# A change to a kernel

A Trainium2 kernel in raw Bass. Each change is traced through the code before it is run; then its result is given, and at the end why.

## The inputs

The reference program's inputs, by name, type and shape:

~~~text
x: float32 [8, 256, 512]
ctx_2048: float32 [8, 256, 512]
L0_xattn_Wq: float32 [256, 256]
L0_xattn_bq: float32 [256]
L0_xattn_Wk: float32 [256, 256]
L0_xattn_bk: float32 [256]
L0_xattn_Wv: float32 [256, 256]
L0_xattn_bv: float32 [256]
L0_xattn_Wo: float32 [256, 256]
L0_xattn_bo: float32 [256]
L0_ffn_rms_weight: float32 [512]
L0_ffn_router_w: float32 [512, 8]
L0_ffn_w_gate: float32 [8, 512, 256]
L0_ffn_w_up: float32 [8, 512, 256]
L0_ffn_w_down: float32 [8, 256, 512]
L0_ffn_sw_gate: float32 [512, 256]
L0_ffn_sw_up: float32 [512, 256]
L0_ffn_sw_down: float32 [256, 512]
~~~

## The kernel

This version passes the check below. Parts that the changes do not touch are left out, as marked.

~~~python
from contextlib import ExitStack
import concourse.bass as bass
from concourse import mybir
ALU = mybir.AluOpType
ACT = mybir.ActivationFunctionType
BF16 = mybir.dt.bfloat16
F32 = mybir.dt.float32
I32 = mybir.dt.int32
AX_X = mybir.AxisListType.X
P = 128
B, C, T = 8, 256, 512
HEADS, KCH = 16, 16
SCALE = float(KCH) ** -0.5
HALVES = 2 * B
HH = 8
CT = C // P
TT = T // P
GH = 4
UNITS = HH * TT
STEPS = UNITS // GH
LEAD = 16
MAXBUF = 4
PARTS = 3
Q_PART = (0, 0, 0, 1, 1, 2)
K_PART = (0, 1, 2, 0, 1, 0)
SROWS = KCH * len(Q_PART)
NBUF = 4
LN_EPS, RMS_EPS = 1e-5, 1e-6
E, F, D = 8, 256, T
FT, DT = F // P, D // P
NTILE = B * C // P
TOPK = 2
BLOCKS = NTILE * TOPK + E - 1
GT = 4
def xattn_ffn_kernel(nc, x, ctxt, wq, bq, wk, bk, wv, bv, wo, bo, rms_w, router_w, w_gate, w_up, w_down,
# ... lines 36 to 38 left out
    parts_dram = nc.dram_tensor("parts_dram", [NBUF, 2, PARTS, P, T], BF16, kind="Internal").ap()
    den_dram = nc.dram_tensor("den_dram", [HH, T], F32, kind="Internal").ap()
    rec_dram = nc.dram_tensor("rec_dram", [HH, T], F32, kind="Internal").ap()
    num_dram = nc.dram_tensor("num_dram", [HH // GH, GH, KCH, T], F32, kind="Internal").ap()
    blocks_in = nc.dram_tensor("blocks_in", [BLOCKS, P, D], F32, kind="Internal").ap()
    blocks_out = nc.dram_tensor("blocks_out", [BLOCKS, P, D], F32, kind="Internal").ap()
    rows_in = blocks_in.rearrange("k p d -> (k p) d")
    rows_out = blocks_out.rearrange("k p d -> (k p) d")
    out_t = out.rearrange("b (o p) t -> (b o) p t", p=P)
    rows_dram = nc.dram_tensor("rows_dram", [NBUF, PARTS, HH * TT, P], BF16, kind="Internal").ap()
    with ExitStack() as outer:
        def sem(name):
            return outer.enter_context(nc.semaphore(name))
        def sb(name, shape, dt=F32, stack=outer):
            return stack.enter_context(nc.sbuf_tensor(name, shape, dt))
        x_sb = sb("x_sb", [P, B * CT, T])
        ident = sb("ident", [P, P])
        zeros = sb("zeros", [P, D])
        stats = sb("stats", [P, B * CT, 6])
# ... lines 58 to 70 left out
        w_rt = sb("w_rt", [P, DT, E])
# ... lines 72 to 74 left out
        def asb(name, shape, dt=F32):
            return sb(name, shape, dt, attn_ctx)
        def aps(name, shape, dt=F32):
            return attn_ctx.enter_context(nc.psum_tensor(name, shape, dt))
# ... lines 79 to 150 left out
        x1_ready = sem("x1_ready")
        OUT_UNITS = (22, 23, 26, 28)
        LOOP_SLOTS = 4
        LOOPS = 3
        sp_wait_reg = [nc.sync.alloc_register(f"sp_wait{i}") for i in range(2)]
        def sync_wait(sp, *waits):
            for (_, value), reg in zip(waits, sp_wait_reg):
                if not isinstance(value, int):
                    sp.reg_mov(reg, value)
            for (sem, value), reg in zip(waits, sp_wait_reg):
                if isinstance(value, int):
                    sp.wait_ge(sem, value)
                else:
                    sp.wait_ge(zeros_ready, 1)
                    sp.wait_ge(sem, reg)
# ... lines 166 to 177 left out
        def at(per_slot, first, it):
            return first + per_slot * LOOP_SLOTS * it
        X1_START = CT + 1
        ATTN_START = 1
        LAST = CT * (B - 1)
# ... lines 183 to 202 left out
        def project_out(pe, s0, o, kt, bank, it):
            b0 = s0 // 2 - 1
            if kt == 0 and o == 0:
                pe.wait_ge(attn_ready, at(1, ATTN_START + 2 * (b0 + 1), it))
                pe.wait_ge(nm_copied, at(1, min(s0 + 2, HALVES), it))
            if kt == 0 and (not isinstance(it, int) or b0 > 0 or o > 0):
                pe.wait_ge(x1_ready, at(1, X1_START + 2 * b0 + o, it))
            mm = nc.tensor.matmul(bank, w_o[:, kt, o * P:(o + 1) * P], attn[:, b0 % 2, kt, :],
                                  start=(kt == 0), stop=(kt == CT - 1))
            if kt == CT - 1:
                mm.then_inc(y_ready, 1)
        def chained(dve, ins):
            count["step"] += 1
            ins.then_inc(dve_step, 1)
            dve.wait_ge(dve_step, count["step"])
        def row_stats(dve, lo, hi):
            for t in range(lo, hi):
                last = nc.vector.bn_stats(stats[:, t, :], x_sb[:, t, :])
            chained(dve, last)
            row_variance(dve, lo, hi)
        def row_variance(dve, lo, hi):
            for t in range(lo, hi):
                last = nc.vector.bn_aggr(mv[:, t, :], stats[:, t, :])
            chained(dve, last)
            nc.vector.tensor_scalar(rs_a[:, lo:hi], mv[:, lo:hi, 1], LN_EPS, None, ALU.add).then_inc(var_ready, 1)
# ... lines 228 to 234 left out
        def row_scale(dve, lo, hi, i):
            row_variance(dve, lo, hi)
            row_rstd(dve, lo, hi, i, rstd)
            chained(dve, nc.vector.tensor_tensor(rs_a[:, lo:hi], mv[:, lo:hi, 1], rstd[:, lo:hi], ALU.mult))
            chained(dve, nc.vector.tensor_tensor(rs_a[:, lo:hi], rs_a[:, lo:hi], rstd[:, lo:hi], ALU.mult))
            nc.vector.tensor_scalar(rs_a[:, lo:hi], rs_a[:, lo:hi], RMS_EPS, None, ALU.add).then_inc(var_ready, 1)
            row_rstd(dve, lo, hi, i + 1, rstd2)
            chained(dve, nc.vector.tensor_tensor(rstd[:, lo:hi], rstd[:, lo:hi], rstd2[:, lo:hi], ALU.mult))
        def invert(dve, n0, it):
            dve.wait_ge(den_loaded, at(16, 16 * (n0 + 1), it))
            nc.vector.reciprocal(den[:, :], den[:, :]).then_inc(den_inverted, 1)
        def divide(dve, n0, it):
            dve.wait_ge(rec_loaded, at(16, 16 * (n0 + 1), it))
            dve.wait_ge(num_loaded, at(16, 16 * (n0 + 1), it))
            half = attn[:, n0 // 2 % 2, n0 % 2, :]
            nc.vector.tensor_tensor(half, half, recip[:, :], ALU.mult).then_inc(attn_ready, 1)
        def residual(dve, s0, o, bank, it):
            b0 = s0 // 2 - 1
            dve.wait_ge(y_ready, 2 * b0 + o + 1 + 4 * it)
            t = CT * b0 + o + 2 * CT * it
            nc.vector.scalar_tensor_tensor(out=x_sb[:, t, :], in0=bank, scalar=bo_all[:, o:o + 1],
                                           in1=x_sb[:, t, :], op0=ALU.add, op1=ALU.add).then_inc(x1_ready, 1)
        def std(act, lo, hi, i):
            act.wait_ge(var_ready, i + 1)
            nc.scalar.activation(rs_b[:, lo:hi], rs_a[:, lo:hi], ACT.Sqrt).then_inc(std_ready, 1)
# ... lines 260 to 324 left out
            def _(pool):
                nc.gpsimd.memset(ident[:, :], 0.0).then_inc(ident_ready, 1)
                pool.wait_ge(ident_ready, 1)
                nc.gpsimd.affine_select(out=ident[:, :], in_=ident[:, :], compare_op=ALU.not_equal, fill=1.0,
                                        base=0, pattern=[[-1, P]], channel_multiplier=1).then_inc(ident_ready, 1)
                for b in range(2):
                    nc.gpsimd.dma_start(c_sb[:, b, :, :], c_t[b]).then_inc(c_loaded[b], 16)
                pool.wait_ge(ident_ready, 2)
                for i in range(NBUF):
                    nc.gpsimd.memset(k_stack[i][SROWS:SROWS + PARTS, :, :], 1.0).then_inc(ones_ready, 1)
                    pool.wait_ge(ones_ready, 2 * i + 1)
                    nc.gpsimd.memset(v_t[i][:, :, :, KCH:32], 1.0).then_inc(ones_ready, 1)
                    pool.wait_ge(ones_ready, 2 * i + 2)
                def split(n0, it):
                    for i in range(2):
                        pool.wait_ge(high_ready, at(2, 2 * n0 + i + 1, it))
                        nc.gpsimd.tensor_tensor(rest[:, i, :], qk32[:, i, :], parts[:, i, 0, :],
                                                ALU.subtract).then_inc(mid_rest_ready, 1)
                        pool.wait_ge(mid_ready, at(2, 2 * n0 + i + 1, it))
                        nc.gpsimd.tensor_tensor(parts[:, i, 2, :], rest[:, i, :], parts[:, i, 1, :],
                                                ALU.subtract).then_inc(low_ready, 1)
                split(0, 0)
                split(1, 0)
                split(2, 0)
                def load_c(n0, it):
                    b0 = n0 // 2
                    pool.wait_ge(v_ready, at(1, n0 - 2, it))
                    nc.gpsimd.dma_start(c_sb[:, b0 % 2, :, :], c_t[b0 + 2 * it]).then_inc(c_loaded[b0 % 2], 16)
                def clear_blocks(s0, it):
                    if s0 == 1:
                        pool.wait_ge(zeros_ready, 1)
                    for k in range(3):
                        nc.gpsimd.dma_start(blocks_in[3 * (s0 - 1) + k + 3 * LOOP_SLOTS * it], zeros[:, :]
                                     ).then_inc(zeroed, 16)
                def slot(s0, it, loop):
                    if s0 % 2 == 1 and (loop or s0 + 3 < HALVES):
                        load_c(s0 + 3, it)
                    if loop or s0 + 3 < HALVES:
                        split(s0 + 3, it)
                    if loop or 0 < s0 <= BLOCKS // 3:
                        clear_blocks(s0, it)
                slots(pool, slot, lambda *a: None)
                pool.wait_ge(zeroed, 16 * BLOCKS)
            @block.scalar
            def _(act):
                def qk_bias(n0, i, it):
                    act.wait_ge(qk_ready, at(2, 2 * n0 + i + 1, it))
                    if not (isinstance(it, int) and n0 == 0):
                        act.wait_ge(mid_rest_ready, at(2, 2 * n0 + i - 1, it))
                    nc.scalar.activation(qk32[:, i, :], proj_ps[:, :], ACT.Identity,
                                         bias=bqk[:, i, n0 % 2:n0 % 2 + 1]).then_inc(qk32_ready, 1)
                def v_copy(n0, it):
                    act.wait_ge(v_ready, at(1, n0 + 1, it))
                    if not (isinstance(it, int) and n0 < NBUF):
                        act.wait_ge(pv_done, at(STEPS, STEPS * (n0 - NBUF + 1), it))
                    nc.scalar.activation(v_t[n0 % NBUF][:, :, :, 0:KCH],
                                         proj_ps[:, :].rearrange("p (s h k) -> p s h k", s=TT, k=KCH),
                                         ACT.Copy).then_inc(vt_copied, 1)
                std(act, 0, CT, 0)
                act.wait_ge(b_loaded, 16 * 6)
                for n in range(3):
                    qk_bias(n, 0, 0)
                    qk_bias(n, 1, 0)
                    v_copy(n, 0)
                    if n == 1:
                        std(act, CT, 2 * CT, 1)
                def pv_copy(g0, it):
                    act.wait_ge(pv_done, at(STEPS, STEPS // 2 * (g0 + 1), it))
                    if g0 % 2 == 0 and g0 >= 2:
                        act.wait_ge(den_written, at(16, 16 * (g0 // 2), it))
                        act.wait_ge(num_written, at(16 * GH, 16 * GH * (g0 // 2), it))
                    nc.scalar.activation(pv_raw[:, g0 // 2 % 2, g0 % 2, :], pv_ps[:, :], ACT.Copy).then_inc(pv_copied, 1)
                def slot(s0, it, loop):
                    proj = loop or s0 + 3 < HALVES
                    for u in range(UNITS):
                        act.wait_ge(st_ready, at(UNITS, UNITS * s0 + u + 1, it))
                        k0 = STEPS * s0 + u // GH
                        if u % GH == 0 and (loop or k0 >= 2):
                            act.wait_ge(pv_done, at(STEPS, k0 - 1, it))
                        nc.scalar.activation(probs[:, k0 % 2, u % GH, :], st_ps[:, u % 2, :],
                                             ACT.Exp, scale=SCALE).then_inc(exp_done, 1)
                        if u == 2 and (loop or s0 > 0):
                            pv_copy(2 * s0 - 1, it)
                        if u == 18:
                            pv_copy(2 * s0, it)
                        if not loop and s0 == 0 and u == 24:
                            std(act, 2 * CT, B * CT, 2)
                        if s0 == HALVES - 1 and u in (4, 8):
                            std(act, 0, LAST, 3 + u // 8)
                        if proj and u in (3, 9):
                            qk_bias(s0 + 3, u // 9, it)
                        if proj and u == 16:
                            v_copy(s0 + 3, it)
                slots(act, slot, lambda s0, it, loop: pv_copy(2 * s0 - 1, it))
# ... lines 419 to 539 left out
                def tail(s0, it, loop):
                    pv(STEPS * s0 - 1, it)
# ... lines 542 to 557 left out
                def mid(n0, i, it):
                    dve.wait_ge(mid_rest_ready, at(2, 2 * n0 + i + 1, it))
                    nc.vector.tensor_copy(parts[:, i, 1, :], rest[:, i, :]).then_inc(mid_ready, 1)
# ... lines 561 to 617 left out
                def row_stats_of(s0, o, it):
                    t = CT * (s0 // 2 - 1) + o + 2 * CT * it
                    dve.wait_ge(x1_ready, X1_START + 2 * (s0 // 2 - 1) + o + 1 + 4 * it)
                    nc.vector.bn_stats(stats[:, bass.ds(t, 1), :], x_sb[:, bass.ds(t, 1), :]).then_inc(stats_ready, 1)
# ... lines 622 to 659 left out
        token_ctx = ExitStack()
        def tsb(name, shape, dt=F32):
            return sb(name, shape, dt, token_ctx)
        def tps(name, shape, dt=F32):
            return token_ctx.enter_context(nc.psum_tensor(name, shape, dt))
        w_gu = tsb("w_gu", [P, E, DT, 2 * F])
        GROUPS = NTILE // GT
        PER = E // GROUPS
        ht_dn = tsb("ht_dn", [P, GROUPS, DT * GT * P])
        w_dn = ht_dn.rearrange("p g (e a d) -> p (g e) a d", e=PER, a=FT)
        h_all = tsb("h_all", [P, NTILE, D])
        silu_g = attn[:, 0, :, :]
        h_in = attn[:, 1, :, :]
        sh_act = pv_raw
# ... lines 674 to 677 left out
        NR = 8
        rt = tsb("rt", [P, NR, NTILE, E])
        small = tsb("small", [P, 16, NTILE])
# ... lines 681 to 688 left out
        before = tsb("before", [P, P], BF16)
        ones_bf = tsb("ones_bf", [P, P], BF16)
        tr_ps = tps("tr_ps", [P, 2, D])
        lg_ps = tps("lg_ps", [P, NTILE, E])
# ... lines 693 to 708 left out
        cnt_ready = sem("cnt_ready")
        slots_ready = sem("slots_ready")
        blocks_ready = sem("blocks_ready")
        scattered = sem("scattered")
        shgu_ready = sem("shgu_ready")
        shsilu_done = sem("shsilu_done")
        shact_ready = sem("shact_ready")
        shdn_ready = sem("shdn_ready")
        shared_added = sem("shared_added")
# ... lines 718 to 722 left out
        act_ready = sem("act_ready")
        act_turned = sem("act_turned")
        actT_ready = sem("actT_ready")
        dn_ready = sem("dn_ready")
        y_copied = sem("y_copied")
        y_stored = [sem(f"y_stored{i}") for i in range(2)]
        GOT = NTILE // 2
        got = [[sem(f"got{c}_{i}") for i in range(GOT)] for c in range(TOPK)]
        mixed = sem("mixed")
        out_stored = sem("out_stored")
        def pairs(eng, step, n):
            rounds = (n - 4) // 2
            for t in range(3):
                step(t, 0)
            with eng.Fori(0, rounds) as it:
                step(3, it)
                step(4, it)
            for t in range(3 + 2 * rounds, n):
                step(t, 0)
        def inner(k0, lag, it):
            return k0 >= lag or not isinstance(it, int)
        with nc.Block() as block:
            @block.sync
            def _(sp):
                denominators(sp, HALVES - 1, 0)
                for e in range(E):
                    for w, at_col in ((w_gate, 0), (w_up, F)):
                        sp.dma_start(w_gu[:, e, :, at_col:at_col + F], w[e].rearrange("(a p) f -> p a f", p=P)
                                     ).then_inc(wgu_loaded, 16)
                def load_down(g):
                    sync_wait(sp, (shgu_ready, FT * (g + 1)))
                    for e in range(PER * g, PER * (g + 1)):
                        sp.dma_start(w_dn[:, e, :, :], w_down[e].rearrange("(a p) d -> p a d", p=P)).then_inc(wdn_loaded, 16)
                def load(k0, it):
                    src = blocks_in[k0 + 2 * it]
                    if inner(k0, 2, it):
                        sync_wait(sp, (in_turned, k0 - 1 + 2 * it))
                    sp.dma_start(h_in[:, k0 % 2, :], src).then_inc(in_loaded[k0 % 2], 16)
                for g in range(GROUPS - 1):
                    load_down(g)
                sync_wait(sp, (scattered, 16 * TOPK * NTILE))
                sync_wait(sp, (y_ready, CT * B))
                load(0, 0)
                load(1, 0)
                load_down(GROUPS - 1)
                with sp.Fori(0, (BLOCKS - 3) // 2) as it:
                    for k0 in range(2):
                        load(k0 + 2, it)
                load(BLOCKS - 1, 0)
                for t in range(NTILE):
                    sync_wait(sp, (mixed, t + 1))
                    sp.dma_start(out_t[t], x_sb[:, t, :]).then_inc(out_stored, 16)
                sync_wait(sp, (out_stored, 16 * NTILE))
            @block.gpsimd
            def _(pool):
                nc.gpsimd.iota(iota_i[:, :], [[1, 64]], base=0, channel_multiplier=0).then_inc(const_ready, 1)
                nc.gpsimd.memset(ones_bf[:, :], 1.0).then_inc(const_ready, 1)
                pool.wait_ge(const_ready, 2)
                nc.gpsimd.affine_select(out=before[:, :], in_=ones_bf[:, :], compare_op=ALU.is_ge, fill=0.0,
                                        base=-1, pattern=[[1, P]], channel_multiplier=-1).then_inc(const_ready, 1)
                pool.wait_ge(h_ready, NTILE)
                pool.wait_ge(slots_ready, 1)
                for t in range(NTILE):
                    for c in range(TOPK):
                        nc.gpsimd.indirect_dma_start(
                            rows_in, bass.IndirectOffsetOnAxis(ap=slot_i[:, c, t:t + 1], axis=0),
                            h_all[:, t, :], None).then_inc(scattered, 16)
                for i in range(2):
                    pool.wait_ge(y_stored[i], 16 * ((BLOCKS + 1 - i) // 2))
                pool.wait_ge(scattered, 16 * TOPK * NTILE)
                for t in range(NTILE):
                    if t >= GOT:
                        pool.wait_ge(mixed, t - GOT + 1)
                    for c in range(TOPK):
                        nc.gpsimd.indirect_dma_start(
                            h_all[:, TOPK * (t % GOT) + c, :], None, rows_out,
                            bass.IndirectOffsetOnAxis(ap=slot_i[:, c, t:t + 1], axis=0)).then_inc(got[c][t % GOT], 16)
            @block.scalar
            def _(act):
                def turn_h(t):
                    act.wait_ge(h_turned, t + 1)
                    dst = ht_dn[:, t // GT, :].rearrange("p (a s) -> p a s", a=DT)[:, :, t % GT * P:(t % GT + 1) * P]
                    nc.scalar.activation(dst, tr_ps[:, t % 2, :].rearrange("p (a t) -> p a t", a=DT),
                                         ACT.Copy).then_inc(ht_ready, 1)
                def silu(j):
                    act.wait_ge(shgu_ready, j + 1)
                    if j >= 2:
                        act.wait_ge(shact_ready, j - 1)
                    nc.scalar.activation(silu_g[:, j % 2, :], big_ps[:, 2 * (j % 2), :], ACT.Silu).then_inc(shsilu_done, 1)
                for t in range(10):
                    turn_h(t)
                silu(0)
                for t in range(10, LAST):
                    turn_h(t)
                silu(1)
                silu(2)
                std(act, LAST, NTILE, 5)
                std(act, LAST, NTILE, 6)
                for t in range(LAST, NTILE):
                    turn_h(t)
                silu(3)
                act.wait_ge(gap_ready, 1)
                nc.scalar.activation(small[:, 3, :], small[:, 2, :], ACT.Exp).then_inc(egap_ready, 1)
                for j in range(4, FT * GROUPS):
                    silu(j)
                def turn_in(k0, it):
                    act.wait_ge(in_turned, k0 + 1 + 2 * it)
                    if inner(k0, 2, it):
                        act.wait_ge(gu_ready, k0 - 1 + 2 * it)
                    nc.scalar.activation(h_t[:, k0 % 2, :, :], tr_ps[:, k0 % 2, :].rearrange("p (a t) -> p a t", a=DT),
                                         ACT.Copy).then_inc(inT_ready, 1)
                def y_copy(k0, it):
                    act.wait_ge(dn_ready, k0 + 1 + 2 * it)
                    if inner(k0, 2, it):
                        act.wait_ge(y_stored[k0 % 2], 16 * (k0 // 2) + 16 * it)
                    nc.scalar.activation(y_sb[:, k0 % 2, :], y_ps[:, k0 % 2, :], ACT.Copy).then_inc(y_copied, 1)
                    act.wait_ge(y_copied, k0 + 1 + 2 * it)
                    act.dma_start(blocks_out[k0 + 2 * it], y_sb[:, k0 % 2, :]).then_inc(y_stored[k0 % 2], 16)
                turn_in(0, 0)
                def step(k0, it):
                    act.wait_ge(gu_ready, k0 + 1 + 2 * it)
                    if k0 >= 1:
                        act.wait_ge(act_ready, k0 + 2 * it)
                    else:
                        act.wait_ge(shact_ready, FT * GROUPS)
                    nc.scalar.activation(silu_g[:, 0, 0:F], gu_ps[:, 0:F], ACT.Silu).then_inc(silu_done, 1)
                    if k0 + 1 < BLOCKS:
                        turn_in(k0 + 1, it)
                    if k0 >= 1:
                        y_copy(k0 - 1, it)
                pairs(act, step, BLOCKS)
                y_copy(BLOCKS - 1, 0)
            @block.tensor
            def _(pe):
                def logits(t):
                    pe.wait_ge(ht_ready, t + 1)
                    for a in range(DT):
                        at_a = a * GT * P + t % GT * P
                        mm = nc.tensor.matmul(lg_ps[:, t, :], ht_dn[:, t // GT, at_a:at_a + P], w_rt[:, a, :],
                                              start=(a == 0), stop=(a == DT - 1))
                    mm.then_inc(lg_ready, 1)
                def turn_h(t):
                    pe.wait_ge(h_ready, t + 1)
                    if t >= LAST:
                        pe.wait_ge(x1_ready, X1_START + CT * B - NTILE + t + 1)
                    elif t >= 2:
                        pe.wait_ge(ht_ready, t - 1)
                    for a in range(DT):
                        mm = nc.tensor.transpose(tr_ps[:, t % 2, a * P:(a + 1) * P], h_all[:, t, a * P:(a + 1) * P],
                                                 ident[:, :])
                    mm.then_inc(h_turned, 1)
                def shared_gates(j):
                    g, c = j // FT, j % FT
                    pe.wait_ge(ht_ready, GT * (g + 1))
                    if j >= 2:
                        pe.wait_ge(shact_ready, j - 1)
                    for i in range(2):
                        for a in range(DT):
                            mm = nc.tensor.matmul(big_ps[:, 2 * (j % 2) + i, :], sh_gu[:, a, i * F + c * P:i * F + (c + 1) * P],
                                                  ht_dn[:, g, a * GT * P:(a + 1) * GT * P],
                                                  start=(a == 0), stop=(a == DT - 1))
                    mm.then_inc(shgu_ready, 1)
                def shared_down(g):
                    for t in range(GT * g, GT * (g + 1)):
                        pe.wait_ge(shact_ready, FT * (g + 1))
                        if t < 2:
                            pe.wait_ge(ht_ready, NTILE - 1 + t)
                        else:
                            pe.wait_ge(shared_added, t - 1)
                        for c in range(FT):
                            mm = nc.tensor.matmul(tr_ps[:, t % 2, :], sh_act[:, g % 2, c, t % GT * P:(t % GT + 1) * P],
                                                  sh_dn[:, c, :], start=(c == 0), stop=(c == FT - 1))
                        mm.then_inc(shdn_ready, 1)
                def out_last(o):
                    pe.wait_ge(ht_ready, LAST - 1 + o)
                    for kt in range(CT):
                        project_out(pe, HALVES, o, kt, tr_ps[:, o, :], 0)
                pe.wait_ge(shared_loaded, 16 * 5)
                for t in range(10):
                    turn_h(t)
                    if t >= 1:
                        logits(t - 1)
                    if t == 5:
                        shared_gates(0)
                for t in range(10, LAST):
                    turn_h(t)
                    logits(t - 1)
                logits(LAST - 1)
                shared_gates(1)
                out_last(0)
                shared_gates(2)
                out_last(1)
                shared_gates(3)
                for t in range(LAST, NTILE):
                    turn_h(t)
                for t in range(LAST, NTILE):
                    logits(t)
                shared_down(0)
                pe.wait_ge(chosen_ready, 1)
                pe.wait_ge(const_ready, 3)
                nc.tensor.matmul(cnt_ps[:, 0, :, :], before[:, :], chosen[:, :, :], start=True, stop=True)
                nc.tensor.matmul(cnt_ps[:, 1, :, :], ones_bf[:, :], chosen[:, :, :], start=True, stop=True,
                                 ).then_inc(cnt_ready, 1)
                shared_gates(4)
                shared_gates(5)
                shared_down(1)
                shared_gates(6)
                shared_gates(7)
                shared_down(2)
                shared_down(3)
                def turn_in(k0, it):
                    pe.wait_ge(in_loaded[k0 % 2], 16 * (k0 // 2 + 1) + 16 * it)
                    if inner(k0, 2, it):
                        pe.wait_ge(inT_ready, k0 - 1 + 2 * it)
                    else:
                        pe.wait_ge(shared_added, NTILE - 1 + k0)
                    for a in range(DT):
                        mm = nc.tensor.transpose(tr_ps[:, k0 % 2, a * P:(a + 1) * P], h_in[:, k0 % 2, a * P:(a + 1) * P],
                                                 ident[:, :])
                    mm.then_inc(in_turned, 1)
                def down(k0, expert, it):
                    pe.wait_ge(actT_ready, k0 + 1 + 2 * it)
                    if inner(k0, 2, it):
                        pe.wait_ge(y_copied, k0 - 1 + 2 * it)
                    for a in range(FT):
                        mm = nc.tensor.matmul(y_ps[:, k0 % 2, :], act_t[:, a, :], w_dn[:, bass.ds(expert, 1), a, :],
                                              start=(a == 0), stop=(a == FT - 1))
                    mm.then_inc(dn_ready, 1)
                def turn_act(k0, it):
                    pe.wait_ge(act_ready, k0 + 1 + 2 * it)
                    if k0 >= 1:
                        pe.wait_ge(actT_ready, k0 + 2 * it)
                    for a in range(FT):
                        mm = nc.tensor.transpose(at_ps[:, a, :], act_gu[:, a * P:(a + 1) * P], ident[:, :])
                    mm.then_inc(act_turned, 1)
                expert_reg = [pe.alloc_register(f"expert_reg{i}") for i in range(2)]
                def load_expert(k0, it):
                    pe.reg_load(expert_reg[k0 % 2], blk_i[0:1, bass.ds(k0 + 2 * it, 1)])
                def expert_of(k0):
                    return pe.snap(expert_reg[k0 % 2], min_val=0, max_val=E - 1)
                pe.wait_ge(blocks_ready, 1)
                pe.wait_ge(shact_ready, FT * GROUPS)
                load_expert(0, 0)
                turn_in(0, 0)
                pe.wait_ge(wgu_loaded, 16 * 2 * E)
# ... lines 968 to 983 left out
                pairs(pe, step, BLOCKS)
                turn_act(BLOCKS - 1, 0)
                down(BLOCKS - 1, expert_of(BLOCKS - 1), 0)
            @block.vector
            def _(dve):
                V = nc.vector
                def make_h(t):
                    V.scalar_tensor_tensor(out=h_all[:, t, :], in0=x_sb[:, t, :], scalar=mv[:, t, 0:1], in1=rms_bc[:, :],
                                           op0=ALU.subtract, op1=ALU.mult).then_inc(h_part, 1)
                    dve.wait_ge(h_part, t + 1)
                    V.tensor_scalar(h_all[:, t, :], h_all[:, t, :], rstd[:, t:t + 1], None, ALU.mult).then_inc(h_ready, 1)
                def shared_act(j):
                    g, c = j // FT, j % FT
                    dve.wait_ge(shsilu_done, j + 1)
                    if g >= 2:
                        dve.wait_ge(shdn_ready, GT * (g - 1))
                    V.tensor_tensor(sh_act[:, g % 2, c, :], silu_g[:, j % 2, :], big_ps[:, 2 * (j % 2) + 1, :],
                                    ALU.mult).then_inc(shact_ready, 1)
                def shared_add(g):
                    for t in range(GT * g, GT * (g + 1)):
                        dve.wait_ge(shdn_ready, t + 1)
                        V.tensor_tensor(x_sb[:, t, :], x_sb[:, t, :], tr_ps[:, t % 2, :], ALU.add).then_inc(shared_added, 1)
                dve.wait_ge(shared_loaded, 16 * 5)
                for t in range(8):
                    make_h(t)
                invert(dve, HALVES - 1, 0)
                for t in range(8, 11):
                    make_h(t)
                dve.wait_ge(num_written, 16 * GH * HALVES)
                shared_act(0)
                for t in range(11, LAST):
                    make_h(t)
                divide(dve, HALVES - 1, 0)
                shared_act(1)
                residual(dve, HALVES, 0, tr_ps[:, 0, :], 0)
                dve.wait_ge(const_ready, 3)
                chained(dve, V.tensor_copy(iota[:, :], iota_i[:, :]))
                chained(dve, V.tensor_scalar(rank[:, :], iota[:, 0:E], -1.0, float(E), ALU.mult, ALU.add))
                dve.wait_ge(x1_ready, X1_START + NTILE - 1)
                V.bn_stats(stats[:, LAST, :], x_sb[:, LAST, :])
                shared_act(2)
                residual(dve, HALVES, 1, tr_ps[:, 1, :], 0)
                dve.wait_ge(x1_ready, X1_START + NTILE)
                chained(dve, V.bn_stats(stats[:, LAST + 1, :], x_sb[:, LAST + 1, :]))
                row_scale(dve, LAST, NTILE, 5)
                for t in range(LAST, NTILE):
                    make_h(t)
                shared_act(3)
                def by_expert(ap):
                    return ap.rearrange("p (t o) -> p t o", o=1).broadcast_to([P, NTILE, E])
                def by_tile(ap):
                    return ap.rearrange("p (o e) -> p o e", o=1).broadcast_to([P, NTILE, E])
                def pick(dst, logit, top):
                    chained(dve, V.tensor_reduce(top, logit, AX_X, ALU.max))
                    chained(dve, V.tensor_tensor(dst, logit, by_expert(top), ALU.is_equal))
                    chained(dve, V.tensor_tensor(dst, dst, by_tile(rank[:, :]), ALU.mult))
                    chained(dve, V.tensor_reduce(small[:, 4, :], dst, AX_X, ALU.max))
                    chained(dve, V.tensor_tensor(dst, dst, by_expert(small[:, 4, :]), ALU.is_equal))
# ... lines 1042 to 1046 left out
                pick(M2, LG2, small[:, 1, :])
                V.tensor_tensor(chosen[:, :, :], M1, M2, ALU.add).then_inc(chosen_ready, 1)
                V.tensor_tensor(small[:, 2, :], small[:, 1, :], small[:, 0, :], ALU.subtract).then_inc(gap_ready, 1)
                shared_add(0)
                dve.wait_ge(egap_ready, 1)
                chained(dve, V.tensor_scalar(small[:, 4, :], small[:, 3, :], 1.0, None, ALU.add))
                chained(dve, V.reciprocal(small[:, 6, :], small[:, 4, :]))
# ... lines 1054 to 1081 left out
                for c, m in enumerate((M1, M2)):
                    chained(dve, V.tensor_tensor(LG, m, POS, ALU.mult))
                    chained(dve, V.tensor_reduce(small[:, 8 + c, :], LG, AX_X, ALU.add))
                V.tensor_copy(slot_i[:, :, :], small[:, 8:10, :]).then_inc(slots_ready, 1)
                shared_act(4)
                chained(dve, V.tensor_tensor(blk[:, 0:BLOCKS, 0:E - 1],
                                             iota[:, 0:BLOCKS].rearrange("p (t o) -> p t o", o=1).broadcast_to([P, BLOCKS, E - 1]),
                                             ends[:, 0:E - 1].rearrange("p (o e) -> p o e", o=1).broadcast_to([P, BLOCKS, E - 1]),
                                             ALU.is_ge))
                chained(dve, V.tensor_reduce(blk_e[:, 0:BLOCKS], blk[:, 0:BLOCKS, 0:E - 1], AX_X, ALU.add))
                V.tensor_copy(blk_i[:, 0:BLOCKS], blk_e[:, 0:BLOCKS]).then_inc(blocks_ready, 1)
                shared_act(5)
                shared_add(1)
                shared_act(6)
                shared_act(7)
                shared_add(2)
                shared_add(3)
                def turn_copy(k0, it):
                    dve.wait_ge(act_turned, k0 + 1 + 2 * it)
                    if k0 >= 1:
                        dve.wait_ge(dn_ready, k0 + 2 * it)
                    V.tensor_copy(act_t[:, :, :], at_ps[:, :, :]).then_inc(actT_ready, 1)
                def step(k0, it):
                    if k0 >= 1:
                        turn_copy(k0 - 1, it)
                    dve.wait_ge(silu_done, k0 + 1 + 2 * it)
                    if k0 >= 1:
                        dve.wait_ge(act_turned, k0 + 2 * it)
                    V.tensor_tensor(act_gu[:, :], silu_g[:, 0, 0:F], gu_ps[:, F:2 * F], ALU.mult).then_inc(act_ready, 1)
                pairs(dve, step, BLOCKS)
                turn_copy(BLOCKS - 1, 0)
                for t in range(NTILE):
                    for c in range(TOPK):
                        dve.wait_ge(got[c][t % GOT], 16 * (t // GOT + 1))
                        mix = V.scalar_tensor_tensor(out=x_sb[:, t, :], in0=h_all[:, TOPK * (t % GOT) + c, :],
                                                     scalar=small[:, 6 + c, t:t + 1], in1=x_sb[:, t, :],
                                                     op0=ALU.mult, op1=ALU.add)
                        if c == 0:
                            chained(dve, mix)
                        else:
                            mix.then_inc(mixed, 1)
        token_ctx.close()
_INS = [n for n in (
    'x', 'ctx_2048', 'L0_xattn_Wq', 'L0_xattn_bq', 'L0_xattn_Wk', 'L0_xattn_bk', 'L0_xattn_Wv', 'L0_xattn_bv',
    'L0_xattn_Wo', 'L0_xattn_bo', 'L0_ffn_rms_weight', 'L0_ffn_router_w', 'L0_ffn_w_gate', 'L0_ffn_w_up',
    'L0_ffn_w_down', 'L0_ffn_sw_gate', 'L0_ffn_sw_up', 'L0_ffn_sw_down')]
def kernel(**inputs):
# ... lines 1129 to 1133 left out
    for name in _INS:
        a = np.ascontiguousarray(inputs[name])
        arrays[f"in_{name}"] = a
        args.append(nc.dram_tensor(f"in_{name}", a.shape, mybir.dt.from_np(a.dtype), kind="ExternalInput").ap())
    args.append(nc.dram_tensor("out_0", (B, C, T), F32, kind="ExternalOutput").ap())
# ... lines 1139 to 1142 left out
~~~

## The check

Each version is built for the chip and then run in the instruction-level simulator with its race detector on. The run must end, and the outputs must be finite and agree with the reference within bounds. A version can fail by a data race, a semaphore race, a deadlock, NaN or inf, wrong values, a read of memory that it has not written, or a refusal by the build. The simulator fills memory that was never written with NaN and refuses most reads of bytes that still belong to an earlier tile.

## Change 1, to the kernel above

~~~diff
--- before.py
+++ after.py
@@ -664,10 +664,14 @@
             return token_ctx.enter_context(nc.psum_tensor(name, shape, dt))
         w_gu = tsb("w_gu", [P, E, DT, 2 * F])
         GROUPS = NTILE // GT
+        GLEN = DT * GT * P
         PER = E // GROUPS
-        ht_dn = tsb("ht_dn", [P, GROUPS, DT * GT * P])
-        w_dn = ht_dn.rearrange("p g (e a d) -> p (g e) a d", e=PER, a=FT)
-        h_all = tsb("h_all", [P, NTILE, D])
+        stretch = tsb("stretch", [P, 2 * GROUPS * GLEN])
+        h_all = stretch[:, GROUPS * GLEN:].rearrange("p (t d) -> p t d", d=D)
+        w_dn = stretch[:, GLEN:(GROUPS + 1) * GLEN].rearrange("p (e a d) -> p e a d", e=E, a=FT)
+        def ht_of(g):
+            g = (g + 1) % GROUPS
+            return stretch[:, g * GLEN:(g + 1) * GLEN].rearrange("p (a s) -> p a s", a=DT)
         silu_g = attn[:, 0, :, :]
         h_in = attn[:, 1, :, :]
         sh_act = pv_raw
@@ -709,6 +713,7 @@
         cnt_ready = sem("cnt_ready")
         slots_ready = sem("slots_ready")
         blocks_ready = sem("blocks_ready")
+        scattered_first = sem("scattered_first")
         scattered = sem("scattered")
         shgu_ready = sem("shgu_ready")
         shsilu_done = sem("shsilu_done")
@@ -726,7 +731,7 @@
         dn_ready = sem("dn_ready")
         y_copied = sem("y_copied")
         y_stored = [sem(f"y_stored{i}") for i in range(2)]
-        GOT = NTILE // 2
+        GOT = (NTILE - GT) // TOPK
         got = [[sem(f"got{c}_{i}") for i in range(GOT)] for c in range(TOPK)]
         mixed = sem("mixed")
         out_stored = sem("out_stored")
@@ -750,7 +755,10 @@
                         sp.dma_start(w_gu[:, e, :, at_col:at_col + F], w[e].rearrange("(a p) f -> p a f", p=P)
                                      ).then_inc(wgu_loaded, 16)
                 def load_down(g):
-                    sync_wait(sp, (shgu_ready, FT * (g + 1)))
+                    if g < GROUPS - 1:
+                        sync_wait(sp, (shgu_ready, FT * (g + 1)))
+                    else:
+                        sync_wait(sp, (scattered_first, 16 * TOPK * GT))
                     for e in range(PER * g, PER * (g + 1)):
                         sp.dma_start(w_dn[:, e, :, :], w_down[e].rearrange("(a p) d -> p a d", p=P)).then_inc(wdn_loaded, 16)
                 def load(k0, it):
@@ -758,13 +766,12 @@
                     if inner(k0, 2, it):
                         sync_wait(sp, (in_turned, k0 - 1 + 2 * it))
                     sp.dma_start(h_in[:, k0 % 2, :], src).then_inc(in_loaded[k0 % 2], 16)
-                for g in range(GROUPS - 1):
+                for g in (0, 1, 3, 2):
                     load_down(g)
-                sync_wait(sp, (scattered, 16 * TOPK * NTILE))
                 sync_wait(sp, (y_ready, CT * B))
+                sync_wait(sp, (scattered, 16 * TOPK * (NTILE - GT)))
                 load(0, 0)
                 load(1, 0)
-                load_down(GROUPS - 1)
                 with sp.Fori(0, (BLOCKS - 3) // 2) as it:
                     for k0 in range(2):
                         load(k0 + 2, it)
@@ -786,22 +793,22 @@
                     for c in range(TOPK):
                         nc.gpsimd.indirect_dma_start(
                             rows_in, bass.IndirectOffsetOnAxis(ap=slot_i[:, c, t:t + 1], axis=0),
-                            h_all[:, t, :], None).then_inc(scattered, 16)
+                            h_all[:, t, :], None).then_inc(scattered_first if t < GT else scattered, 16)
                 for i in range(2):
                     pool.wait_ge(y_stored[i], 16 * ((BLOCKS + 1 - i) // 2))
-                pool.wait_ge(scattered, 16 * TOPK * NTILE)
+                pool.wait_ge(scattered, 16 * TOPK * (NTILE - GT))
                 for t in range(NTILE):
                     if t >= GOT:
                         pool.wait_ge(mixed, t - GOT + 1)
                     for c in range(TOPK):
                         nc.gpsimd.indirect_dma_start(
-                            h_all[:, TOPK * (t % GOT) + c, :], None, rows_out,
+                            h_all[:, GT + TOPK * (t % GOT) + c, :], None, rows_out,
                             bass.IndirectOffsetOnAxis(ap=slot_i[:, c, t:t + 1], axis=0)).then_inc(got[c][t % GOT], 16)
             @block.scalar
             def _(act):
                 def turn_h(t):
                     act.wait_ge(h_turned, t + 1)
-                    dst = ht_dn[:, t // GT, :].rearrange("p (a s) -> p a s", a=DT)[:, :, t % GT * P:(t % GT + 1) * P]
+                    dst = ht_of(t // GT)[:, :, t % GT * P:(t % GT + 1) * P]
                     nc.scalar.activation(dst, tr_ps[:, t % 2, :].rearrange("p (a t) -> p a t", a=DT),
                                          ACT.Copy).then_inc(ht_ready, 1)
                 def silu(j):
@@ -809,21 +816,20 @@
                     if j >= 2:
                         act.wait_ge(shact_ready, j - 1)
                     nc.scalar.activation(silu_g[:, j % 2, :], big_ps[:, 2 * (j % 2), :], ACT.Silu).then_inc(shsilu_done, 1)
-                for t in range(10):
+                for t in range(GT + 1):
                     turn_h(t)
                 silu(0)
-                for t in range(10, LAST):
+                for t in range(GT + 1, LAST):
                     turn_h(t)
-                silu(1)
-                silu(2)
                 std(act, LAST, NTILE, 5)
                 std(act, LAST, NTILE, 6)
+                silu(1)
                 for t in range(LAST, NTILE):
                     turn_h(t)
-                silu(3)
+                silu(2)
                 act.wait_ge(gap_ready, 1)
                 nc.scalar.activation(small[:, 3, :], small[:, 2, :], ACT.Exp).then_inc(egap_ready, 1)
-                for j in range(4, FT * GROUPS):
+                for j in range(3, FT * (GROUPS - 1)):
                     silu(j)
                 def turn_in(k0, it):
                     act.wait_ge(in_turned, k0 + 1 + 2 * it)
@@ -844,7 +850,7 @@
                     if k0 >= 1:
                         act.wait_ge(act_ready, k0 + 2 * it)
                     else:
-                        act.wait_ge(shact_ready, FT * GROUPS)
+                        act.wait_ge(shact_ready, FT * (GROUPS - 1))
                     nc.scalar.activation(silu_g[:, 0, 0:F], gu_ps[:, 0:F], ACT.Silu).then_inc(silu_done, 1)
                     if k0 + 1 < BLOCKS:
                         turn_in(k0 + 1, it)
@@ -852,13 +858,15 @@
                         y_copy(k0 - 1, it)
                 pairs(act, step, BLOCKS)
                 y_copy(BLOCKS - 1, 0)
+                act.wait_ge(act_ready, BLOCKS)
+                for j in range(FT * (GROUPS - 1), FT * GROUPS):
+                    silu(j)
             @block.tensor
             def _(pe):
                 def logits(t):
                     pe.wait_ge(ht_ready, t + 1)
                     for a in range(DT):
-                        at_a = a * GT * P + t % GT * P
-                        mm = nc.tensor.matmul(lg_ps[:, t, :], ht_dn[:, t // GT, at_a:at_a + P], w_rt[:, a, :],
+                        mm = nc.tensor.matmul(lg_ps[:, t, :], ht_of(t // GT)[:, a, t % GT * P:(t % GT + 1) * P], w_rt[:, a, :],
                                               start=(a == 0), stop=(a == DT - 1))
                     mm.then_inc(lg_ready, 1)
                 def turn_h(t):
@@ -879,7 +887,7 @@
                     for i in range(2):
                         for a in range(DT):
                             mm = nc.tensor.matmul(big_ps[:, 2 * (j % 2) + i, :], sh_gu[:, a, i * F + c * P:i * F + (c + 1) * P],
-                                                  ht_dn[:, g, a * GT * P:(a + 1) * GT * P],
+                                                  ht_of(g)[:, a, :],
                                                   start=(a == 0), stop=(a == DT - 1))
                     mm.then_inc(shgu_ready, 1)
                 def shared_down(g):
@@ -898,44 +906,38 @@
                     for kt in range(CT):
                         project_out(pe, HALVES, o, kt, tr_ps[:, o, :], 0)
                 pe.wait_ge(shared_loaded, 16 * 5)
-                for t in range(10):
+                for t in range(LAST):
                     turn_h(t)
                     if t >= 1:
                         logits(t - 1)
-                    if t == 5:
+                    if t == GT:
                         shared_gates(0)
-                for t in range(10, LAST):
-                    turn_h(t)
-                    logits(t - 1)
                 logits(LAST - 1)
+                out_last(0)
+                out_last(1)
                 shared_gates(1)
-                out_last(0)
-                shared_gates(2)
-                out_last(1)
-                shared_gates(3)
                 for t in range(LAST, NTILE):
                     turn_h(t)
                 for t in range(LAST, NTILE):
                     logits(t)
-                shared_down(0)
+                shared_gates(2)
                 pe.wait_ge(chosen_ready, 1)
                 pe.wait_ge(const_ready, 3)
                 nc.tensor.matmul(cnt_ps[:, 0, :, :], before[:, :], chosen[:, :, :], start=True, stop=True)
                 nc.tensor.matmul(cnt_ps[:, 1, :, :], ones_bf[:, :], chosen[:, :, :], start=True, stop=True,
                                  ).then_inc(cnt_ready, 1)
+                shared_gates(3)
+                shared_down(0)
+                shared_down(1)
                 shared_gates(4)
                 shared_gates(5)
-                shared_down(1)
-                shared_gates(6)
-                shared_gates(7)
                 shared_down(2)
-                shared_down(3)
                 def turn_in(k0, it):
                     pe.wait_ge(in_loaded[k0 % 2], 16 * (k0 // 2 + 1) + 16 * it)
                     if inner(k0, 2, it):
                         pe.wait_ge(inT_ready, k0 - 1 + 2 * it)
                     else:
-                        pe.wait_ge(shared_added, NTILE - 1 + k0)
+                        pe.wait_ge(shared_added, NTILE - GT - 1 + k0)
                     for a in range(DT):
                         mm = nc.tensor.transpose(tr_ps[:, k0 % 2, a * P:(a + 1) * P], h_in[:, k0 % 2, a * P:(a + 1) * P],
                                                  ident[:, :])
@@ -961,7 +963,7 @@
                 def expert_of(k0):
                     return pe.snap(expert_reg[k0 % 2], min_val=0, max_val=E - 1)
                 pe.wait_ge(blocks_ready, 1)
-                pe.wait_ge(shact_ready, FT * GROUPS)
+                pe.wait_ge(shact_ready, FT * (GROUPS - 1))
                 load_expert(0, 0)
                 turn_in(0, 0)
                 pe.wait_ge(wgu_loaded, 16 * 2 * E)
@@ -984,6 +986,12 @@
                 pairs(pe, step, BLOCKS)
                 turn_act(BLOCKS - 1, 0)
                 down(BLOCKS - 1, expert_of(BLOCKS - 1), 0)
+                pe.wait_ge(act_ready, BLOCKS)
+                pe.wait_ge(actT_ready, BLOCKS)
+                shared_gates(6)
+                pe.wait_ge(y_copied, BLOCKS)
+                shared_gates(7)
+                shared_down(3)
             @block.vector
             def _(dve):
                 V = nc.vector
@@ -999,36 +1007,32 @@
                         dve.wait_ge(shdn_ready, GT * (g - 1))
                     V.tensor_tensor(sh_act[:, g % 2, c, :], silu_g[:, j % 2, :], big_ps[:, 2 * (j % 2) + 1, :],
                                     ALU.mult).then_inc(shact_ready, 1)
+                def shared_add_tile(t):
+                    dve.wait_ge(shdn_ready, t + 1)
+                    V.tensor_tensor(x_sb[:, t, :], x_sb[:, t, :], tr_ps[:, t % 2, :], ALU.add).then_inc(shared_added, 1)
                 def shared_add(g):
                     for t in range(GT * g, GT * (g + 1)):
-                        dve.wait_ge(shdn_ready, t + 1)
-                        V.tensor_tensor(x_sb[:, t, :], x_sb[:, t, :], tr_ps[:, t % 2, :], ALU.add).then_inc(shared_added, 1)
+                        shared_add_tile(t)
                 dve.wait_ge(shared_loaded, 16 * 5)
                 for t in range(8):
                     make_h(t)
                 invert(dve, HALVES - 1, 0)
-                for t in range(8, 11):
+                for t in range(8, LAST):
                     make_h(t)
+                divide(dve, HALVES - 1, 0)
                 dve.wait_ge(num_written, 16 * GH * HALVES)
                 shared_act(0)
-                for t in range(11, LAST):
-                    make_h(t)
-                divide(dve, HALVES - 1, 0)
-                shared_act(1)
-                residual(dve, HALVES, 0, tr_ps[:, 0, :], 0)
                 dve.wait_ge(const_ready, 3)
                 chained(dve, V.tensor_copy(iota[:, :], iota_i[:, :]))
                 chained(dve, V.tensor_scalar(rank[:, :], iota[:, 0:E], -1.0, float(E), ALU.mult, ALU.add))
-                dve.wait_ge(x1_ready, X1_START + NTILE - 1)
-                V.bn_stats(stats[:, LAST, :], x_sb[:, LAST, :])
-                shared_act(2)
-                residual(dve, HALVES, 1, tr_ps[:, 1, :], 0)
-                dve.wait_ge(x1_ready, X1_START + NTILE)
-                chained(dve, V.bn_stats(stats[:, LAST + 1, :], x_sb[:, LAST + 1, :]))
+                for o in range(CT):
+                    residual(dve, HALVES, o, tr_ps[:, o, :], 0)
+                    dve.wait_ge(x1_ready, X1_START + LAST + o + 1)
+                    chained(dve, V.bn_stats(stats[:, LAST + o, :], x_sb[:, LAST + o, :]))
                 row_scale(dve, LAST, NTILE, 5)
                 for t in range(LAST, NTILE):
                     make_h(t)
-                shared_act(3)
+                shared_act(1)
                 def by_expert(ap):
                     return ap.rearrange("p (t o) -> p t o", o=1).broadcast_to([P, NTILE, E])
                 def by_tile(ap):
@@ -1047,7 +1051,7 @@
                 pick(M2, LG2, small[:, 1, :])
                 V.tensor_tensor(chosen[:, :, :], M1, M2, ALU.add).then_inc(chosen_ready, 1)
                 V.tensor_tensor(small[:, 2, :], small[:, 1, :], small[:, 0, :], ALU.subtract).then_inc(gap_ready, 1)
-                shared_add(0)
+                shared_act(2)
                 dve.wait_ge(egap_ready, 1)
                 chained(dve, V.tensor_scalar(small[:, 4, :], small[:, 3, :], 1.0, None, ALU.add))
                 chained(dve, V.reciprocal(small[:, 6, :], small[:, 4, :]))
@@ -1083,19 +1087,18 @@
                     chained(dve, V.tensor_tensor(LG, m, POS, ALU.mult))
                     chained(dve, V.tensor_reduce(small[:, 8 + c, :], LG, AX_X, ALU.add))
                 V.tensor_copy(slot_i[:, :, :], small[:, 8:10, :]).then_inc(slots_ready, 1)
-                shared_act(4)
+                shared_act(3)
                 chained(dve, V.tensor_tensor(blk[:, 0:BLOCKS, 0:E - 1],
                                              iota[:, 0:BLOCKS].rearrange("p (t o) -> p t o", o=1).broadcast_to([P, BLOCKS, E - 1]),
                                              ends[:, 0:E - 1].rearrange("p (o e) -> p o e", o=1).broadcast_to([P, BLOCKS, E - 1]),
                                              ALU.is_ge))
                 chained(dve, V.tensor_reduce(blk_e[:, 0:BLOCKS], blk[:, 0:BLOCKS, 0:E - 1], AX_X, ALU.add))
                 V.tensor_copy(blk_i[:, 0:BLOCKS], blk_e[:, 0:BLOCKS]).then_inc(blocks_ready, 1)
+                shared_add(0)
+                shared_add(1)
+                shared_act(4)
                 shared_act(5)
-                shared_add(1)
-                shared_act(6)
-                shared_act(7)
                 shared_add(2)
-                shared_add(3)
                 def turn_copy(k0, it):
                     dve.wait_ge(act_turned, k0 + 1 + 2 * it)
                     if k0 >= 1:
@@ -1110,16 +1113,27 @@
                     V.tensor_tensor(act_gu[:, :], silu_g[:, 0, 0:F], gu_ps[:, F:2 * F], ALU.mult).then_inc(act_ready, 1)
                 pairs(dve, step, BLOCKS)
                 turn_copy(BLOCKS - 1, 0)
-                for t in range(NTILE):
+                def mix(t):
                     for c in range(TOPK):
                         dve.wait_ge(got[c][t % GOT], 16 * (t // GOT + 1))
-                        mix = V.scalar_tensor_tensor(out=x_sb[:, t, :], in0=h_all[:, TOPK * (t % GOT) + c, :],
-                                                     scalar=small[:, 6 + c, t:t + 1], in1=x_sb[:, t, :],
-                                                     op0=ALU.mult, op1=ALU.add)
+                        done = V.scalar_tensor_tensor(out=x_sb[:, t, :], in0=h_all[:, GT + TOPK * (t % GOT) + c, :],
+                                                      scalar=small[:, 6 + c, t:t + 1], in1=x_sb[:, t, :],
+                                                      op0=ALU.mult, op1=ALU.add)
                         if c == 0:
-                            chained(dve, mix)
+                            chained(dve, done)
                         else:
-                            mix.then_inc(mixed, 1)
+                            done.then_inc(mixed, 1)
+                shared_act(6)
+                for t in range(4):
+                    mix(t)
+                shared_act(7)
+                mix(4)
+                for t in range(NTILE - GT, NTILE):
+                    shared_add_tile(t)
+                for t in range(5, NTILE):
+                    if t == NTILE - GT:
+                        dve.wait_ge(shared_added, NTILE)
+                    mix(t)
         token_ctx.close()
 _INS = [n for n in (
     'x', 'ctx_2048', 'L0_xattn_Wq', 'L0_xattn_bq', 'L0_xattn_Wk', 'L0_xattn_bk', 'L0_xattn_Wv', 'L0_xattn_bv',
~~~

### Trace

1. The diff in order, with B*CT = NTILE = 16, GROUPS = 4, GT = 4, FT = 2, LAST = 14, BLOCKS = 39, GLEN = 2048.
   - `ht_dn` and `h_all` become views of `stretch`; `w_dn` moves; `ht_of(g)` is new.
   - Semaphore `scattered_first` is new; `GOT` goes from 8 to 6.
   - SP: `load_down` order is 0, 1, 3, 2; group 3 waits on `scattered_first`; the `scattered` threshold changes.
   - Pool: the scatter semaphore is split; gathers land at `GT + ...`.
   - ACT: `turn_h`, `std` and `silu` are reordered; silu(6) and silu(7) move behind the blocks.
   - PE: gates, downs and `out_last` are reordered; gates 6, 7 and `shared_down(3)` move behind the blocks; `turn_in` thresholds change.
   - DVE: the order changes to match; `shared_add_tile` and `mix(t)` are new.

2. Layout of `stretch`, in floats. The size is 2*4*2048 = 16384, equal to the old 8192 + 8192, so space does not grow. `h_all` is [8192, 16384), 16 tiles of 512. `w_dn` is [2048, 10240), 8 experts of 1024. `ht_of(0..3)` start at 2048, 4096, 6144 and 0. Experts 0-1 cover ht group 0, 2-3 group 1, 4-5 group 2, and 6-7 cover [8192, 10240), which is `h_all` tiles 0..3. Group 3 of ht, [0, 2048), is under nothing else.

3. Can `load_down(0..2)` overwrite ht still being read? Group 0 is read by logits(0..3) and gates 0, 1. At t = 4 PE issues turn_h(4), logits(3), gates(0). The load waits `shgu_ready >= 2`, set by gates(1), and the Trainium skill's TensorE page says matmuls complete in program order. Group 1 waits 4 (gates 3, after logits 7). Group 2 waits 6 (gates 5). All closed.

4. Can `load_down(3)` overwrite h_all tiles 0..3 too early? Their readers are transposes 0..3 and eight scatters. `scattered_first >= 16*2*4 = 128` is the full sum of those eight. The transposes precede gates(3), and SP has already waited `shgu_ready >= 4` for group 1. The `make_h` writes are covered by Pool's `h_ready` wait of 16. Closed.

5. Does `load(0,0)` read `blocks_in` before every scatter lands? SP has passed 128 on `scattered_first` and then `16*2*12 = 384` on `scattered`, both full totals, so no partial count of mixed DMAs can satisfy them. The `y_ready >= 16` wait still precedes the write to `h_in`, which is `attn[:, 1]`, read by the last projection.

6. Gathers: `GT + 2*(t%6) + c` runs 4..15, above the end of `w_dn` (tile 4 starts at 10240). Pool waits 384 on `scattered`, so tiles 4..15 have been read. For t = 6 it waits `mixed >= 1`, for t = 15 `mixed >= 10`, which is mix(9) on slot 3, the slot of t = 15. Mix(15) waits `got >= 16*3`, from t = 3, 9, 15. Closed.

7. Start of the token block, for a cycle. ACT: turn_h(0..4), silu(0), turn_h(5..13), std 5, 6, silu(1), turn_h(14, 15), silu(2), gap. PE issues turn_h(4) before gates(0), so ACT reaches silu(0). DVE does make_h(0..13), divide, shared_act(0), then residual 0 at `y_ready` 15, from out_last(0). Projection o = 1 waits `x1_ready` 3+14+1 = 18, supplied by residual 0; DVE waits the same 18 and then 19. std 5 and 6 are met by row_scale. Then make_h(14, 15) and shared_act(1), which needs silu(1) and gates(1); neither waits on turn_h(14). No cycle.

8. The wait on `num_written` now follows divide. Divide writes `attn[:, 1, 1, :]`, not `pv_raw`; shared_act(0), the first writer of `sh_act`, still follows the wait.

9. Middle part. gates(2) waits `shact_ready >= 1`; silu(2) the same; shared_act(2) precedes the egap wait, and silu(2) precedes the gap wait, after `gap_ready` has been incremented by DVE. gates(3) precedes shared_down(0), whose t = 0, 1 wait `ht_ready` 15, 16 for tr_ps. shared_down(0) at t = 2 needs `shared_added` 1; DVE gets there after shared_act(3), fed by silu(3). shared_down(1) ends on `shared_added` 6; then gates 4, 5 (3 and 4 on `shact_ready`) and DVE's shared_act(4), which waits `shdn_ready >= 4`. Then shared_down(2). No cycle.

10. Entry to the blocks: turn_in(0) waits `shared_added` 11, turn_in(1) waits 12: tiles 10 and 11 are the last users of tr_ps 0 and 1. PE and ACT wait `shact_ready >= 6`, so silu_g and big_ps readers 4 and 5 are done. Closed.

11. The deferred group. gates(6) writes big_ps banks 0, 1 after `act_ready` 39 and `actT_ready` 39; gates(7) writes 2, 3 after `y_copied` 39. The declarations of gu_ps, at_ps and y_ps are left out; those waits cover the last reader of each. ht_of(3) is intact by step 2. silu(6) waits `act_ready` 39, so silu_g[:, 0] has been read.

12. shared_down(3) writes tr_ps[:, 0] at t = 12 after `shared_added` 11, yet turn_in(38) used that slot. Is ACT's copy done? Silu(38) is queued on ACT behind that copy, strict FIFO, and `act_ready` 39 follows it. The PE wait on `inT_ready` belonging to the gate matmul is in left-out lines; the data need points to it. The printed lines show no failure.

13. Tail cycle: shared_act(6) needs silu(6) and gates(6); mixes 0..3 need gathers behind `y_stored` totals, incremented by ACT's DMAs before silu(6). gates(7) and silu(7) need only `shact_ready` 6. Adds 12..15 interleave with shared_down(3): t = 14 waits `shared_added` 13, after add 12. Gathers t = 0..5 need no mix, so mix(4) and mix(5) are fed. No cycle.

14. Same-engine reads of x_sb: the Trainium skill's VectorE page warns that DRAIN does not protect a read after write. For tile 12 on, `dve.wait_ge(shared_added, NTILE)` stands before mix(12). Tiles 0..11 are covered by PE's wait of 12 in turn_in(1), which reaches DVE through the blocks. The c = 0 to c = 1 pair is chained.

15. `sh_act[:, 1]` is rewritten by shared_act(6) under `shdn_ready >= 8`, covering group 1. Whether h_t, act_t or y_sb alias pv_raw or the shared weights is in left-out declarations; it matters now that group 3 runs late, but no printed line shows it.

16. Forecast: the riskiest new access is the load of experts 6-7 over h_all tiles 0..3, closed by `sync_wait(sp, (scattered_first, 16 * TOPK * GT))` together with the preceding `shgu_ready` wait. No printed line leads to a fault; the remaining risk is an alias in left-out lines. A pass is expected.

Verdict before the run: it passes the check (chance of passing: 84 in 100).

### Result

The version passed the check.

## Why change 1 passed

A near version deadlocked:

~~~text
DeadlockException: Deadlock detected!
simulate(): machine quiescent with 13 timeline(s) still parked — deadlock:
  Core 0: DVE waits for ACT, ACT waits for PE, PE waits for DVE.
  The program has branches, so an instruction said to be still to come may never run.
  Core 0: DVE is stuck at I-6960 (EventSemaphore, just before kernel.py:1008): shsilu_done (Sem177) is 4 and must be >= 5. ACT I-5833 (Activation, kernel.py:818) would add 1, but comes 1 instruction after I-5832, where ACT is stuck; 3 more instructions would add to it.
[cut]
~~~

From that version to this one:

~~~diff
--- before.py
+++ after.py
@@ -1096,6 +1096,6 @@
                 V.tensor_copy(blk_i[:, 0:BLOCKS], blk_e[:, 0:BLOCKS]).then_inc(blocks_ready, 1)
                 shared_add(0)
+                shared_add(1)
                 shared_act(4)
-                shared_add(1)
                 shared_act(5)
                 shared_add(2)
~~~

The fragile place is the order of `shared_add(1)` and `shared_act(4)` on DVE. PE runs `shared_down(0)`, `shared_down(1)`, then `shared_gates(4)`. In `shared_down`, `pe.wait_ge(shared_added, t - 1)` makes t = 6 wait for 5. `shared_add(0)` supplies only 4; the fifth is tile 4, the first of `shared_add(1)`. Here that call stands before `shared_act(4)`, so PE can finish and issue gates(4).

In the near version `shared_act(4)` came first. DVE waits for `shsilu_done` 5, from silu(4) on ACT; silu(4) needs `shgu_ready` 5, from gates(4); gates(4) stands behind `shared_down(1)`, which needs `shared_added` 5 from DVE. The message prints DVE's wait (4, must be >= 5) and the circle DVE, ACT, PE. The waits of ACT and PE are cut, so those two are likely, from the code: ACT's other wait, `shact_ready` 3, is already met by four acts.

The kernel before change 1 issued gates 4 and 5 ahead of `shared_down(1)`, which protected the same DVE order there. The rule comes from the code: each queue takes its waits in order, and `tr_ps` has two slots, so PE can run only two tiles ahead of the adds. The cycle involves no timing, so it would likely hang a chip too; not run.

The trace in hindsight. The forecast was right. Step 9 decided it: "shared_down(1) ends on `shared_added` 6" is the edge at stake (t = 7; t = 6 needs 5). It closed with "No cycle" without quoting that `shared_add(1)` precedes `shared_act(4)`, the one line whose place matters, so the cause was only partly reached.

Step 13 is false in "gates(7) and silu(7) need only `shact_ready` 6": gates(7) also follows `pe.wait_ge(y_copied, BLOCKS)`, which is 39, and waits `ht_ready` 16; silu(7) also waits `shgu_ready` 8. No cycle follows from these.

Steps 11, 12 and 15 leaned on left-out declarations or waits. The pass shows no fault there in the simulator; it settles nothing about the chip.

To carry over. When a change moves PE matmul groups past each other while they share a two-slot PSUM buffer with DVE adds, write the DVE calls beside the PE calls and check that each add PE waits for stands before any DVE wait fed by a later PE group.
